# A change to a kernel

A Trainium2 kernel in raw Bass. Each change is traced through the code before it is run; then its result is given, and at the end why.

## The inputs

From the reference program:

~~~python
kernel_name = 'mk_cond_seq_d2_seqx_r4_9d95fd'
~~~

The reference program's inputs, by name, type and shape:

~~~text
x: float32 [8, 512, 256]
cond_1024: float32 [8, 256]
mask_BxS_bf1: bool [8, 512]
mask_BxS_bk0: bool [8, 512]
L0_cond_torus_dist: float32 [1, 512, 512]
L0_cond_ln1_g: float32 [256]
L0_cond_ln1_b: float32 [256]
L0_cond_Wqkv: float32 [256, 768]
L0_cond_Wout: float32 [256, 256]
L0_cond_torus_scale: float32 [16]
L0_cond_ln2_g: float32 [256]
L0_cond_ln2_b: float32 [256]
L0_cond_W1: float32 [256, 1024]
L0_cond_b1: float32 [1024]
L0_cond_W2: float32 [1024, 256]
L0_cond_b2: float32 [256]
L0_cond_Wt: float32 [256, 512]
L0_cond_bt: float32 [512]
L1_cond_qkv_w: float32 [256, 768]
L1_cond_proj_w: float32 [256, 256]
L1_cond_proj_b: float32 [256]
L1_cond_fc1_w: float32 [256, 1024]
L1_cond_fc1_b: float32 [1024]
L1_cond_fc2_w: float32 [1024, 256]
L1_cond_fc2_b: float32 [256]
L1_cond_ada1_w: float32 [256, 256]
L1_cond_ada1_b: float32 [256]
L1_cond_ada2_w: float32 [256, 1536]
L1_cond_ada2_b: float32 [1536]
~~~

## The kernel

This version passes the check below. Parts that the changes do not touch are left out, as marked.

~~~python
from contextlib import ExitStack
import concourse.bass as bass
from concourse import mybir
ALU = mybir.AluOpType
ACT = mybir.ActivationFunctionType
F32 = mybir.dt.float32
F32R = mybir.dt.float32r
U8 = mybir.dt.uint8
I32 = mybir.dt.int32
P = 128
EPS = 1e-5
PAD = 1e30
QUERY_SCALE = (-0.25, 0.25)
def build(nc, d, out):
    B, L, D = d["x"].shape
    H = d["L0_cond_torus_scale"].shape[0]
    F = d["L0_cond_W1"].shape[1]
    HD = D // H
    TT = L // P
    DC = D // P
    FCH = F // P
    HG = 4
    G = H // HG
# ... lines 24 to 27 left out
    KROWS = MASK_AT + 1
    UNITS = 2 * H
    HALF = L // 2
    GQ = 2 * G
# ... lines 32 to 34 left out
    PEAK_AT = KROWS
    ALL_ROWS = KROWS + 4
    ROWS_LOADED = 4 * 16
    STORED = 2 * len(TERMS) * 16
    N = 2 * B
    DENSE = 3
    assert HD == 16 and TT == 4 and DC == 2 and G == 4 and FCH == 8
    FIRST = {0: [("v", 0)], 1: [("v", 1)], 2: [("t3", 0), ("t3", 1)], 3: [("v", 2)], 4: [("v", 3)],
             5: [("wout", 0)], 6: [("wout", 1)], 8: [("t1", 0), ("wout", 2)], 9: [("t1", 1)], 10: [("wout", 3)],
             12: [("qk", 0)], 13: [("qk", 1)], 14: [("qk", 2)], 15: [("t2", 0)], 16: [("t2", 1)],
             18: [("up", 0), ("up", 1), ("up", 2), ("up", 3)], 19: [("qk", 3)],
             21: [("up", 4), ("up", 5), ("up", 6), ("up", 7)],
             25: [("down", 0)], 28: [("down", 1)], 31: [("down", 2)], 35: [("down", 3)]}
    AMID = (18, 21)
    AHEAD = {33: 0, 35: 1}
    STEPS = UNITS + 5
    FIRST_DOWN = {22: (0, 3), 23: (3, 4), 24: (4, 7), 25: (7, 10), 26: (10, 13), 27: (13, 14), 28: (14, 17), 29: (17, 20),
# ... lines 52 to 65 stand in the diff
           17: [("up", 0), ("up", 1)], 19: [("up", 2), ("up", 3)], 21: [("up", 4), ("up", 5)],
           23: [("up", 6), ("up", 7)], 26: [("down", 0)], 28: [("down", 1)], 30: [("down", 2)], 32: [("down", 3)]}
    ANY_DOWN = {25 + n: (4 * n, 4 * n + 4) for n in range(FCH)}
    ANY_NORM = {2: ("norm", 1), 8: ("stats", 0), 10: ("norm", 0)}
    ATTEND = 7
    OUT = 8
    TOKENS = 9
    DIVIDE = 10
    TURN = 2
    FRONT = ("t1", "qk")
    BACK = ("t3", "wout", "t2", "up", "down")
    def begun(n, u):
        return 0 < n < B and u in AHEAD.values()
    def amid(n, k):
        return n > 0 and k in AMID
    def bias_by_act(u):
        return u % 4 == 3
# ... lines 83 to 88 left out
    for second in (HEADS, ANY):
# ... lines 90 to 99 left out
    with ExitStack() as ctx:
        def sb(name, shape, dt=F32):
            return ctx.enter_context(nc.sbuf_tensor(name, shape, dt))
# ... lines 103 to 109 left out
        qk_rows = dram("qk_rows", (N, 2, H, HROWS, L))
        mod_rows = dram("mod_rows", (B, 4 * D))
        flags = dram("flags", (1, 1), I32)
        score = ctx.enter_context(nc.psum_tensor("score", [P, 2, L], F32))
        score_bank = [score[:, i, :] for i in range(2)]
# ... lines 115 to 128 left out
        scale = sb("scale", [P, H])
# ... lines 130 to 143 left out
        branches = [branch, shifted_rows(2)]
        feat_a = sb("feat_a", [P, 2, DC, L], F32R)
        feat_m = sb("feat_m", [P, 2, DC, L], F32R)
        qk_high = sb("qk_high", [P, 4, L], F32R)
        qk_low = sb("qk_low", [P, 4, L], F32R)
        q_rows = sb("q_rows", [ALL_ROWS, G, HG // 2, L], F32R)
        k_rows = sb("k_rows", [ALL_ROWS, 2, HG // 2, 2, L], F32R)
        v_ext = sb("v_ext", [P, TT, H, SLOT])
        bias = sb("bias", [P, 2, 2, L])
        no_bias = sb("no_bias", [P, L])
        probs = sb("probs", [P, RING, TT, HALF])
        head_probs = probs[:, :, 0:2, :].rearrange("p r a b -> p r (a b)")
        head_out = sb("head_out", [P, 2, HALF])
        all_out = head_out[:, :, :].rearrange("p a b -> p (a b)")
        inv_sum = sb("inv_sum", [P, TT, HG])
        attn = sb("attn", [P, TT, D])
        hidden = sb("hidden", [P, FCH, L])
# ... lines 161 to 167 stand in the diff
        mean_var = sb("mean_var", [P, 2, TT, 2])
        var_eps = sb("var_eps", [P, 2, TT])
        rstd = sb("rstd", [P, 2, TT])
        mask_row = sb("mask_row", [1, L], U8)
        mask_neg = sb("mask_neg", [1, L], F32R)
        mask_col = sb("mask_col", [P, TT], U8)
        mask_colf = sb("mask_colf", [P, TT])
        staged = probs[:, :, :, :].rearrange("p a b c -> p (a b c)")
        raw_qkv = staged[:, 0:6 * D].rearrange("p (c n) -> p c n", c=DC)
        raw_qkv_2 = [rows[:, :, :].rearrange("p a b -> p (a b)")[:, 0:3 * D] for rows in (x_norm, attn)]
        raw_out = [staged[:, 6 * D:8 * D].rearrange("p (c n) -> p c n", c=DC),
                   dist[:, 0, :].rearrange("p (c n) -> p c n", c=DC)]
        raw_up = [staged[:, 8 * D:16 * D].rearrange("p (c n) -> p c n", c=DC),
                  bias[:, :, :, :].rearrange("p c a b -> p c (a b)")]
        all_masks = sb("all_masks", [B, EARLY], U8)
        early_max = sb("early_max", [B, 1])
        early_any = sb("early_any", [1, 1])
# ... lines 185 to 190 left out
        ada1_col = sb("ada1_col", [P, DC])
        w_t = attn[:, :, :].rearrange("p a b -> p (a b)").rearrange("p (c n) -> p c n", c=DC)
        ada1 = x_res[:, 0:2, :]
        ada2 = hidden[:, 0:6, :].rearrange("p a b -> p (a b)").rearrange("p (c n) -> p c n", c=DC)
        ada = shifted[0:B, :, :, :].rearrange("p a b c -> p (a b c)")[:, 0:6 * D]
        mod_out = x_res[0:B, :, :].rearrange("p a b -> p (a b)")
        names = ("cond_loaded", "wqkv_loaded", "dist_loaded", "rest_loaded", "wout_loaded", "wup_loaded",
                 "down_loaded", "ada_loaded", "masks_loaded", "qkv_high", "out_high", "up_high",
                 "qkv_split", "out_split", "up_split", "pool_consts", "ones_set", "value_ones", "cond_ready", "tp_ready",
                 "ab_ready", "ab_step", "ada1_ready", "silu_ready", "ada_ready", "ada_step", "mod_ready",
                 "early_ready", "early_turned", "flag_step", "flag_ready", "mod_stored", "flag_stored",
                 "x_loaded", "res_loaded", "mask_loaded", "mask_ready", "col_loaded", "col_ready", "vmask_ready",
                 "mod_loaded", "halves_stored0", "halves_stored1", "base_free", "group0_loaded", "group1_loaded", "few0_loaded", "few1_loaded", "few2_loaded", "few3_loaded",
                 "scores_ready", "scores_used", "bias_ready", "act_bias_ready", "no_bias_set", "peak_ready",
                 "shifted_ready", "turned_ready", "probs_ready", "probs_used", "head_out_ready", "token_ready",
                 "inv_ready", "attn_ready", "dense_ready", "dense_used0", "dense_used1", "dense_used2",
                 "t1_high", "t2_high", "t3_high", "qk_high", "t1_low", "t2_low",
                 "stats_ready0", "stats_ready1", "mean_ready0", "mean_ready1", "var_ready0", "var_ready1",
                 "rstd_ready0", "rstd_ready1", "norm_ready0", "norm_ready1", "bias_added", "mid_ready",
                 "res_ready0", "res_ready1", "scaled", "y_ready", "y_stored", "scale_step", "row_ones", "peak_high",
                 "split_ready", "peak_turned", "peaks_ready", "peaks_loaded", "mean_minus", "norm_shift_ready", "normed",
                 "y_scaled", "y_done", "last_ready", "tile_stats0", "tile_stats1", "tile_mean0", "tile_mean1", "tile_var0",
                 "tile_var1", "tile_rstd0", "tile_rstd1")
        s = {name: sem(name) for name in names}
        def short(n):
            return n >= B and not chosen["any"]
        def key_slot(g):
            return slice(L - P * (g // 2 + 1), L - P * (g // 2))
        def few_loaded(eng, n, g):
            if n == B and g < 2:
                eng.wait_ge(s[f"group{g}_loaded"], ROWS_LOADED * (2 * B + 1))
            else:
                eng.wait_ge(s[f"few{g}_loaded"], ROWS_LOADED * (n - B + g // 2))
        def by_tiles(m, i):
            return short(m) and (i == 0 or m == N - 1)
        def tile_count(m, i, t):
            return TT * (m - B) * (1 - i) + t + 1
        def res_of(m):
            return res_rows[(m - B) % 2] if short(m) else x_res[:, :, :]
        def mod_of(m):
            return mods[(m - B) % 2] if short(m) else mod
# ... lines 232 to 242 left out
        def halves_ready(eng, name, n):
            if n < B and name != "t3":
# ... lines 245 to 266 left out
        def _(sp):
# ... lines 268 to 272 left out
            def x_free(m):
                if m < B:
                    sp.wait_ge(s["norm_ready0"], m + 1)
                else:
                    piece_ready(sp, ("t1", DC - 1), m)
# ... lines 278 to 290 left out
            def store_half(m, c):
                piece_read(sp, ("qk", c), m)
                heads = slice(H // 2 * (c // 2), H // 2 * (c // 2) + H // 2)
# ... lines 294 to 297 left out
            def load_few(m, g):
                sp.wait_ge(s[f"halves_stored{g // 2}"], STORED * (m + 1))
                sp.wait_ge(s["mask_ready"], m + 1)
                if m > B:
                    sp.wait_ge(s["turned_ready"], TILES * (m - 1) + TILES // G * (g + 1))
                loaded = s[f"few{g}_loaded"]
                heads = slice(HG * g, HG * (g + 1))
                sp.dma_start(q_rows[0:MASK_AT, g, :, :].bitcast(F32),
# ... lines 306 to 312 left out
            def load_group(m, g):
# ... lines 314 to 317 left out
                if m > 0 or g > 1:
                    sp.wait_ge(s["scores_ready"], TILES * m + TILES // G * (g - 1))
                loaded = s[f"group{g % 2}_loaded"]
                heads = slice(HG * g, HG * (g + 1))
                sp.dma_start(q_rows[0:MASK_AT, g % 2, :, :].bitcast(F32),
# ... lines 323 to 329 left out
            def next_mask(m):
                for g in range(G if short(m - 1) else 2):
# ... lines 332 to 353 left out
            def load_down(pre, down, up_b, down_b):
                load(w_down[:, :, :], d[pre + down].rearrange("(c p) n -> p c n", p=P), "down_loaded")
                load(up_bias[:, :], d[pre + up_b].rearrange("(c p) -> p c", p=P), "down_loaded")
                load(down_bias[:, :], d[pre + down_b].unsqueeze(0).broadcast_to([P, D]), "down_loaded")
            def prologue():
                with nc.allow_non_contiguous_dma(reason="small vectors laid on partitions"):
# ... lines 360 to 368 left out
                    load(scale[:, :], d["L0_cond_torus_scale"].unsqueeze(0).broadcast_to([P, H]), "dist_loaded")
# ... lines 370 to 394 left out
                for a in range(2):
                    for x in range(2):
                        at = PEAK_AT + 2 * a + x
                        sp.dma_start(k_rows[at:at + 1, :, :, a, :].bitcast(F32),
                                     q_rows[MASK_AT:KROWS, 0:2, :, :].bitcast(F32)).then_inc(s["row_ones"], 16)
            def short_turn(n):
# ... lines 401 to 428 left out
                if n == B:
                    store_y(B - 1)
                    piece_read(sp, ("up", FCH - 1), B - 1)
                    piece_read(sp, ("up", FCH - 2), B - 1)
                    piece_ready(sp, ("down", TT - 1), B - 1)
# ... lines 434 to 439 left out
            def turn(n):
# ... lines 441 to 455 left out
                if n == B - 1:
                    sp.wait_ge(s["y_stored"], 16 * (n - 1))
                    load(raw_qkv_2[0], d["L1_cond_qkv_w"][0:P, :], "wqkv_loaded")
                    piece_ready(sp, ("t3", DC - 1), n - 1)
# ... lines 460 to 489 left out
                if n == B:
                    store_y(B - 1)
                    piece_read(sp, ("up", FCH - 1), B - 1)
                    piece_read(sp, ("up", FCH - 2), B - 1)
                    piece_ready(sp, ("down", TT - 1), B - 1)
# ... lines 495 to 506 left out
        def _(pool):
            def inverse_std(m, i):
                if by_tiles(m, i):
                    for t in range(TT):
                        count = tile_count(m, i, t)
                        pool.wait_ge(s[f"tile_mean{i}"], count)
                        pool.tensor_scalar_add(var_eps[:, i, t:t + 1], mean_var[:, i, t, 1:2], EPS)\
                            .then_inc(s[f"tile_var{i}"], 1)
                        pool.wait_ge(s[f"tile_var{i}"], count)
# ... lines 516 to 524 left out
            def make_bias(n, u):
# ... lines 526 to 529 left out
                pool.tensor_scalar(bias[:, u % 2, :, :], dist[:, 2 * half:2 * half + 2, :], scale[:, h:h + 1], 0.0,
                                   ALU.mult, ALU.add).then_inc(s["bias_ready"], 1)
            def subtract_max(n, u):
                for i in range(2):
                    t = 2 * u + i
                    pool.wait_ge(s["scores_used"], TILES * n + t + 1)
                    ins = pool.tensor_scalar(shifted[:, u % 3, i, :], shifted[:, u % 3, i, :], -1.0,
                                             row_max[:, t % 6:t % 6 + 1], ALU.mult, ALU.add)
                ins.then_inc(s["shifted_ready"], 1)
            def mask(m):
                pool.wait_ge(s["mask_loaded"], 16 * m + 16)
                pad = -PAD if m < B else PAD
                pool.tensor_scalar(mask_neg[:, :], mask_row[:, :], pad, -pad,
                                   ALU.mult, ALU.add).then_inc(s["mask_ready"], 1)
                pool.wait_ge(s["mask_ready"], m + 1)
            def value_mask(m):
# ... lines 546 to 549 left out
                pool.tensor_copy(v_ext[:, :, :, HD], mask_colf[:, :].unsqueeze(2).broadcast_to([P, TT, H]))\
# ... lines 551 to 564 left out
            def prologue():
# ... lines 566 to 573 left out
                pool.memset(q_rows[MASK_AT:ALL_ROWS, :, :, :].bitcast(F32), 1.0).then_inc(s["ones_set"], 1)
# ... lines 575 to 589 left out
            def norm_offset(m):
                pool.tensor_scalar(minus_mean[:, :], mean_var[:, 1, :, 0], -1.0, 0.0, ALU.mult, ALU.add)\
                    .then_inc(s["mean_minus"], 1)
                pool.wait_ge(s["mean_minus"], m - B + 1)
                pool.tensor_tensor(norm_shift[:, :], minus_mean[:, :], rstd[:, 1, :], ALU.mult)\
                    .then_inc(s["norm_shift_ready"], 1)
                pool.wait_ge(s["norm_shift_ready"], m - B + 1)
            def finish_y(m):
                pool.wait_ge(s["normed"], m - B + 1)
                pool.tensor_tensor(x_norm[:, :, :], x_norm[:, :, :],
                                   mod_of(m)[:, 2:3, :].broadcast_to([P, TT, D]), ALU.mult).then_inc(s["y_scaled"], 1)
# ... lines 601 to 604 left out
            def short_turn(n):
                if n == B:
                    back(n - 1)
                else:
                    add_shift(n - 1, 0)
                    inverse_std(n - 1, 0)
                    piece_ready(pool, ("up", 0), n - 1)
# ... lines 612 to 651 left out
            def epilogue():
                if short(N - 1):
                    add_shift(N - 1, 0)
                    inverse_std(N - 1, 0)
                    piece_ready(pool, ("up", 0), N - 1)
# ... lines 657 to 663 left out
        def _(pe):
# ... lines 665 to 675 left out
            def down_chunks(m, first, last):
                for i, c in (divmod(x, FCH) for x in range(first, last)):
                    piece = ("down", i)
                    if i == 0 and c == 0:
                        for last_up in range(DENSE):
                            piece_read(pe, ("up", FCH - 1 - last_up), m)
# ... lines 682 to 688 left out
            def dense(piece, m):
                name, i = piece
                if name == "down":
# ... lines 692 to 696 left out
                if name == "t1":
# ... lines 698 to 701 left out
                elif name == "qk" and i == 0:
                    pe.wait_ge(s["qkv_split"], 1 if m < B else 1 + DC)
                    halves_ready(pe, "t1", m)
                elif name == "t3":
                    pe.wait_ge(s["attn_ready"], GQ * m + GQ)
                elif name == "wout" and i == 0:
                    pe.wait_ge(s["out_split"], part)
                    halves_ready(pe, "t3", m)
# ... lines 710 to 714 left out
                elif name == "up" and i == 0:
# ... lines 716 to 718 left out
                if name == "t1":
# ... lines 720 to 727 left out
                elif name == "t3":
                    mm = transposes(bank, attn, i)
                elif name == "wout":
# ... lines 731 to 744 left out
            def scores(n, u):
# ... lines 746 to 748 left out
                for i in range(2):
# ... lines 750 to 753 left out
                    pe.matmul(score_bank[t % 2], q_rows[0:KROWS, g % 2, j // 2, q0:q0 + P],
                              k_rows[0:KROWS, g % 2, j // 2, j % 2, :], start=True, stop=True).then_inc(s["scores_ready"], 1)
            def turn_unit(n, u):
                pe.wait_ge(s["shifted_ready"], UNITS * n + u + 1)
                for pair in range(2):
                    z = 2 * u + pair
                    if n > 0 or z > 1:
                        pe.wait_ge(s["probs_ready"], TILES * n + z - 1)
                    for kk in range(2):
                        kt = 2 * pair + kk
# ... lines 764 to 789 left out
            def pair_scores_of(n, q):
                g, pair = q // 2, q % 2
                if pair == 0:
                    few_loaded(pe, n, g)
                if q > 0 or n > B:
                    pe.wait_ge(s["peaks_ready"], H // 2 * (n - B) + q)
                else:
                    pe.wait_ge(s["scores_used"], TILES * B)
                for t in range(TT):
                    mm = pe.matmul(score[:, t // 2, HALF * (t % 2):HALF * (t % 2) + HALF],
                                   q_rows[0:KROWS, g, pair, P * t:P * t + P],
                                   k_rows[0:KROWS, g % 2, pair, :, key_slot(g)], start=True, stop=True)
                mm.then_inc(s["scores_ready"], 2 * TT)
            def turn_peaks(n, q):
                pe.wait_ge(s["split_ready"], H // 2 * (n - B) + q + 1)
                pe.transpose(score_bank[0][0:4 * TT, 0:P], split_peak[:, :].bitcast(F32), ident[:, :])\
                    .then_inc(s["peak_turned"], 1)
            def turned_scores_of(n, q):
                g, pair = q // 2, q % 2
                if n == B and q == 0:
                    pe.wait_ge(s["row_ones"], 64)
                pe.wait_ge(s["peaks_loaded"], 16 * (H // 2 * (n - B) + q + 1))
                for a in range(2):
                    h = 2 * q + a
                    pe.wait_ge(s["probs_ready"], TILES * n + (TT * (h - 1) if n > B or h > 0 else 0))
                    pe.matmul(turned_bank[a][:, :], k_rows[:, g % 2, pair, a, key_slot(g)], q_rows[:, g, pair, :],
                              start=True, stop=True).then_inc(s["turned_ready"], TT)
            def attend_heads(n, g):
                if g == 0:
                    piece_read(pe, ("v", TT - 1), n)
                    pe.wait_ge(s["vmask_ready"], n - B + 1)
                pe.wait_ge(s["probs_ready"], TILES * n + TT * HG * (g + 1))
                pe.wait_ge(s["attn_ready"], GQ * n + 2 * g)
                for j in range(HG):
                    mm = pe.matmul(pv_bank[SLOT * j:SLOT * j + SLOT, :], v_ext[:, TT - 1, HG * g + j, :],
                                   head_probs[:, (HG * g + j) % RING, :], start=True, stop=True,
                                   skip_group_check=True)
                mm.then_inc(s["probs_used"], 2)
            def heads_to_tokens(n, g):
                pe.wait_ge(s["head_out_ready"], GQ * n + 2 * g + 2)
                for t in range(TT):
                    mm = pe.transpose(pv_bank[:, P * t:P * t + P], all_out[:, P * t:P * t + P], ident[:, :])
                mm.then_inc(s["token_ready"], 2)
            def prologue():
# ... lines 834 to 844 left out
                for c in range(DC):
                    for k in range(DC):
                        mm = pe.matmul(pv_bank[:, B * c:B * c + B], ada1[:, k, P * c:P * c + P], cond_t[:, k, :],
                                       start=(k == 0), stop=(k == DC - 1))
                mm.then_inc(s["ada1_ready"], 1)
                pe.wait_ge(s["early_ready"], 1)
                pe.transpose(turned_bank[1][0:1, 0:B], early_max[:, :], ident[0:B, 0:B]).then_inc(s["early_turned"], 1)
                pe.wait_ge(s["silu_ready"], DC)
                for c in range(3):
                    for k in range(DC):
                        mm = pe.matmul((score_bank[0], score_bank[1], turned_bank[0])[c][0:B, :], u_t[:, k, :],
                                       ada2[:, k, L * c:L * c + L], start=(k == 0), stop=(k == DC - 1))
                    mm.then_inc(s["ada_ready"], 1)
                pe.wait_ge(s["ada_step"], 3)
                pe.wait_ge(s["flag_step"], 1)
                pe.wait_ge(s["value_ones"], 1)
                pe.wait_ge(s["ones_set"], 2)
# ... lines 862 to 887 stand in the diff
                    if k < UNITS and not begun(n, k) and not (n < B and amid(n, k - 1)):
                        scores(n, k)
                    if n + 1 < B and k in AHEAD:
                        scores(n + 1, AHEAD[k])
                    if k >= ATTEND and (k - ATTEND) % 4 == 0 and (k - ATTEND) // 4 < GQ:
                        attend(n, (k - ATTEND) // 4)
                    if TURN <= k < TURN + UNITS:
                        turn_unit(n, k - TURN)
                    if k >= TOKENS and (k - TOKENS) % 4 == 0:
                        to_tokens(n, (k - TOKENS) // 4)
                    for i, (piece, m) in enumerate(pieces(table, k, n)):
                        if n < B and amid(n, k) and i == 2:
                            scores(n, k + 1)
                        dense(piece, m)
                    if n > 0 and k in down:
                        down_chunks(n - 1, *down[k])
                for gq in range(GQ):
                    if TOKENS + 4 * gq >= STEPS:
                        to_tokens(n, gq)
            def epilogue():
                for piece, m in listed(ANY if chosen["any"] else HEADS, N):
# ... lines 909 to 912 left out
        def _(act):
# ... lines 914 to 919 left out
            def dense(piece, m):
                name, i = piece
                if name in ("wout", "down"):
# ... lines 923 to 925 left out
                if name in ("t1", "t2", "t3"):
                    high = (feat_a if name == "t1" else feat_m)[:, 0, i, :]
                    if m < B and name != "t3":
                        if name == "t1":
# ... lines 930 to 946 left out
                elif name == "v":
# ... lines 948 to 951 left out
                    act.activation(v_ext[:, i, :, 0:HD], bank[:, 0:D].rearrange("p (h e) -> p h e", h=H),
                                   ACT.Copy, scale=1.0 if m < B else mask_colf[:, i:i + 1])\
                        .then_inc(used(piece, m), 1)
                elif name == "up":
# ... lines 956 to 966 left out
            def exps(n, u):
# ... lines 968 to 971 left out
                for pair in range(2):
                    z = 2 * u + pair
                    act.wait_ge(s["turned_ready"], TILES * n + z + 1)
                    act.activation(probs[:, u % RING, 2 * pair:2 * pair + 2, :],
                                   turned_bank[z % 2][:, :].rearrange("p (a c) -> p a c", a=2), ACT.Exp)\
                        .then_inc(s["probs_ready"], 1)
            def take_out(n, gq):
                act.wait_ge(s["probs_used"], GQ * n + gq + 1)
                if n > 0 or gq > 1:
                    act.wait_ge(s["attn_ready"], GQ * n + gq - 1)
                act.activation(head_out[:, gq % 2, :], pv_bank[:, 0:HALF], ACT.Copy).then_inc(s["head_out_ready"], 1)
            def head_exp(n, h):
                if h == 0:
                    act.wait_ge(s["probs_used"], GQ * n)
                elif h >= RING and (h - RING) % HG == 0:
                    act.wait_ge(s["probs_used"], GQ * n + 2 * ((h - RING) // HG + 1))
                act.wait_ge(s["turned_ready"], TILES * n + TT * h + TT)
                act.activation(head_probs[:, h % RING, :], turned_bank[h % 2][:, :], ACT.Exp)\
                    .then_inc(s["probs_ready"], TT)
# ... lines 991 to 997 stand in the diff
                act.wait_ge(s["y_stored"], 16 * m)
                for t in range(TT):
                    ins = act.activation(x_norm[:, t, :], branches[1][:, t, :], ACT.Identity,
                                         scale=rstd[:, 1, t:t + 1], bias=norm_shift[:, t:t + 1])
                ins.then_inc(s["normed"], 1)
            def take_heads_out(n, g):
                act.wait_ge(s["probs_used"], GQ * n + 2 * g + 2)
                act.wait_ge(s["attn_ready"], GQ * n + 2 * g)
                act.activation(all_out, pv_bank[:, :], ACT.Copy).then_inc(s["head_out_ready"], 2)
            def prologue():
                act.wait_ge(s["cond_loaded"], 16 * 6)
                act.activation(cond_g[:, :, :], cond_t[:, :, :], ACT.Gelu_apprx_tanh).then_inc(s["cond_ready"], 1)
                take_high(w_qkv, raw_qkv, "wqkv_loaded", "qkv_high", 1)
                for piece, m in listed(FIRST, -1):
                    dense(piece, m)
                act.wait_ge(s["ada_loaded"], 16 * 4)
                act.wait_ge(s["ada1_ready"], 1)
                for c in range(DC):
                    act.activation(u_t[:, c, :], pv_bank[:, B * c:B * c + B], ACT.Silu,
                                   bias=ada1_col[:, c:c + 1]).then_inc(s["silu_ready"], 1)
                take_high(w_out, raw_out[0], "wout_loaded", "out_high", 1)
                take_high(w_up, raw_up[0], "wup_loaded", "up_high", 1)
                act.wait_ge(s["rest_loaded"], 48)
                act.wait_ge(s["dist_loaded"], 32)
                act.wait_ge(s["value_ones"], 1)
            def turn(n):
                if short(n):
                    for p in range(HEAD_STEPS):
                        for k in range(3 * p, 3 * p + 2):
                            for piece, m in pieces(HEADS, k, n):
# ... lines 1028 to 1040 stand in the diff
                            take_high(w_out, raw_out[1], "wout_loaded", "out_high", 2)
                        if n == B and p == HEAD_STEPS - 1:
                            take_high(w_up, raw_up[1], "wup_loaded", "up_high", 2)
                    return
                for k in range(STEPS):
                    if k >= OUT and (k - OUT) % 4 == 0:
                        take_out(n, (k - OUT) // 4)
                    for piece, m in pieces(FIRST if n < B else ANY, k, n):
                        dense(piece, m)
                    if 1 <= k <= UNITS:
                        exps(n, k - 1)
                    if n < B and k + 2 < UNITS and bias_by_act(k + 2):
                        make_bias(n, k + 2)
                    if n == B - 1 and k in (6, 7):
                        take_qkv_high(k - 6)
                    if n == B and k == 15:
                        piece_ready(act, ("wout", TT - 1), n - 1)
# ... lines 1058 to 1063 left out
            def epilogue():
                for piece, m in listed(ANY if chosen["any"] else HEADS, N):
                    dense(piece, m)
                    if piece == ("t3", DC - 1) and short(N - 1):
# ... lines 1068 to 1070 left out
        def _(dve):
# ... lines 1072 to 1087 left out
            def norm_apply(m, i, src):
                dve.wait_ge(s[f"rstd_ready{i}"], m + 1)
                for t in range(TT):
                    ins = dve.tensor_scalar(x_norm[:, t, :], src[:, t, :], mean_var[:, i, t, 0:1],
                                            rstd[:, i, t:t + 1], ALU.subtract, ALU.mult)
                ins.then_inc(s[f"norm_ready{i}"], 1)
            def modulate(m, i, tiles):
# ... lines 1095 to 1098 left out
                for t in tiles:
                    dve.scalar_tensor_tensor(out=x_norm[:, t, :], in0=branch[:, t, :], scalar=mean_var[:, i, t, 0:1],
                                             in1=mod[:, 2 * i, :], op0=ALU.subtract, op1=ALU.mult)\
# ... lines 1102 to 1105 left out
                for t in tiles:
                    dve.wait_ge(s["scaled"], 2 * TT * (m - B) + TT * i + t + 1)
                    ins = dve.scalar_tensor_tensor(out=out_t[:, t, :], in0=x_norm[:, t, :],
                                                   scalar=rstd[:, i, t:t + 1], in1=x_res[:, t, :],
                                                   op0=ALU.mult, op1=ALU.add)
# ... lines 1111 to 1120 left out
            def scale_tile(m, i, t):
# ... lines 1122 to 1124 left out
                dve.scalar_tensor_tensor(out=branches[i][:, t, :], in0=branches[i][:, t, :],
                                         scalar=mean_var[:, i, t, 0:1], in1=mod_of(m)[:, 2 * i, :],
                                         op0=ALU.subtract, op1=ALU.mult).then_inc(s["scaled"], 1)
            def add_tile(m, i, t):
# ... lines 1129 to 1133 left out
                dve.scalar_tensor_tensor(out=out_t[:, t, :], in0=branches[i][:, t, :], scalar=rstd[:, i, t:t + 1],
                                         in1=res_of(m)[:, t, :], op0=ALU.mult, op1=ALU.add).then_inc(s[done], 1)
# ... lines 1136 to 1138 left out
            def first_norm(what, i, m):
# ... lines 1140 to 1146 left out
                elif what == "stats":
                    last_tiles_read("wout", m)
                    norm_stats(m, 1, x_res)
                else:
                    if m + 2 < B:
                        piece_ready(dve, ("t1", DC - 1), m + 2)
# ... lines 1153 to 1155 left out
            def second_norm(what, i, m, tiles=range(TT)):
                if what == "stats":
                    last_tiles_read(("wout", "down")[i], m)
# ... lines 1159 to 1183 left out
            def dense(piece, m):
                name, i = piece
                bank = bank_of(piece, m)
                if name in ("t1", "t2", "t3"):
                    dve.wait_ge(s[name + "_high"], DC * m + i + 1)
                    feat = feat_a if name == "t1" else feat_m
                    if m < B and name != "t3":
# ... lines 1191 to 1195 left out
                elif name == "qk":
                    dve.wait_ge(s["qk_high"], 4 * m + i + 1)
                    dve.scalar_tensor_tensor(out=qk_low[:, i, :], in0=bank[:, :],
                                             scalar=QUERY_SCALE[m // B] if i % 2 == 0 else 1.0,
                                             in1=qk_high[:, i, :].bitcast(F32), op0=ALU.mult,
                                             op1=ALU.subtract).then_inc(used(piece, m), 1)
                elif name == "wout":
# ... lines 1203 to 1209 left out
                elif name == "down":
# ... lines 1211 to 1215 left out
                    if short(m) and i == 0:
                        dve.wait_ge(s["normed"], m - B)
# ... lines 1218 to 1222 left out
                    if i == TT - 1 and m < B:
                        last_tiles_read("down", m)
                        dve.sem_inc(s["y_ready"], 1)
            def shift_scores(n, u):
                for i in range(2):
# ... lines 1228 to 1234 left out
                    if n < B:
                        dve.tensor_tensor_reduce(shifted[:, u % 3, i, :], score_bank[t % 2], bias[:, u % 2, i, :],
                                                 1.0, 3.0e38, ALU.add, ALU.min, row_max[:, t % 6:t % 6 + 1])\
                            .then_inc(s["scores_used"], 1)
                    else:
                        dve.tensor_tensor_reduce(shifted[:, u % 3, i, :], score_bank[t % 2], no_bias[:, :],
# ... lines 1241 to 1249 left out
            def divide(n, gq):
                dve.wait_ge(s["token_ready"], GQ * n + gq + 1)
                if gq == 0 and n > 0:
                    piece_ready(dve, ("t3", DC - 1), n - 1)
# ... lines 1254 to 1257 left out
                for i in range(2):
                    ins = dve.tensor_tensor(attn[:, t0 + i, HG * HD * g:HG * HD * (g + 1)]
                                            .rearrange("p (j e) -> p j e", j=HG), heads[:, i, :, 0:HD],
                                            inv_sum[:, i, :].unsqueeze(2).broadcast_to([P, HG, HD]), ALU.mult)
                ins.then_inc(s["attn_ready"], 1)
            def peaks_of(n, q):
                count = H // 2 * (n - B) + q + 1
                dve.wait_ge(s["scores_ready"], TILES * n + 2 * TT * (q + 1))
                dve.tensor_reduce(row_max[:, :].rearrange("p (a t) -> p t a", a=2), pair_scores,
                                  mybir.AxisListType.X, ALU.max).then_inc(s["peak_ready"], 1)
                dve.wait_ge(s["peak_ready"], count)
                peak = row_max[:, :].rearrange("p (a t) -> p a t", a=2)
                parts = split_peak[:, :].rearrange("p (a x t) -> p a x t", a=2, x=2)
                dve.tensor_copy(parts[:, :, 0, :], peak).then_inc(s["peak_high"], 1)
                dve.wait_ge(s["peak_high"], count)
                dve.tensor_tensor(parts[:, :, 1, :], peak, parts[:, :, 0, :].bitcast(F32), ALU.subtract)\
                    .then_inc(s["split_ready"], 1)
# ... lines 1275 to 1283 stand in the diff
                if g == 0:
                    piece_ready(dve, ("t3", DC - 1), n - 1)
                heads = pv_bank[:, :].rearrange("p (t j e) -> p t j e", t=TT, e=SLOT)
                dve.reciprocal(inv_sum[:, :, :], heads[:, :, :, HD]).then_inc(s["inv_ready"], 2)
                dve.wait_ge(s["inv_ready"], GQ * n + 2 * g + 2)
                dve.tensor_tensor(attn[:, :, HG * HD * g:HG * HD * (g + 1)].rearrange("p t (j e) -> p t j e", j=HG),
                                  heads[:, :, :, 0:HD],
                                  inv_sum[:, :, :].unsqueeze(3).broadcast_to([P, TT, HG, HD]), ALU.mult)\
                    .then_inc(s["attn_ready"], 2)
            def prologue():
                dve.memset(v_ext[:, :, :, :], 0.0).then_inc(s["value_ones"], 1)
                dve.wait_ge(s["value_ones"], 1)
                dve.memset(v_ext[:, :, :, HD], 1.0).then_inc(s["value_ones"], 1)
                first_norm("stats", 0, 0)
                dve.wait_ge(s["cond_loaded"], 16 * 6)
                dve.wait_ge(s["tp_ready"], 1)
                dve.tensor_tensor(tp[:, :, :], token_bank[:, 0:4 * B].rearrange("p (c b) -> p c b", c=4),
                                  bt_col[:, :].unsqueeze(2).broadcast_to([P, 4, B]), ALU.add).then_inc(s["ab_step"], 1)
# ... lines 1302 to 1304 left out
                for x in range(2):
                    ins = dve.tensor_tensor(ab[:, x, :, :], tp[:, 0:2, :],
                                            ln1_gb[:, x, :].unsqueeze(2).broadcast_to([P, DC, B]), ALU.mult)
# ... lines 1308 to 1322 left out
                for c in range(3):
                    dve.wait_ge(s["ada_ready"], c + 1)
                    bank = (score_bank[0], score_bank[1], turned_bank[0])[c]
# ... lines 1326 to 1328 left out
                for i in range(2):
                    shift, factor, gate = (ada[:, (3 * i + x) * D:(3 * i + x + 1) * D] for x in range(3))
                    dve.scalar_tensor_tensor(out=mod_out[:, 2 * i * D:(2 * i + 1) * D], in0=factor, scalar=1.0,
                                             in1=gate, op0=ALU.add, op1=ALU.mult)
                    ins = dve.tensor_tensor(mod_out[:, (2 * i + 1) * D:(2 * i + 2) * D], shift, gate, ALU.mult)
# ... lines 1334 to 1338 left out
            def turn(n):
                if short(n):
                    for p in range(HEAD_STEPS):
                        if p == 2:
                            if n == B:
                                first_norm("norm", 1, n - 1)
                            else:
                                for t in range(TT):
                                    add_tile(n - 1, 0, t)
                        for piece, m in pieces(HEADS, 3 * p, n):
                            dense(piece, m)
                        if 2 <= p < 2 + H // 2:
                            peaks_of(n, p - 2)
                        for piece, m in pieces(HEADS, 3 * p + 1, n):
                            dense(piece, m)
                        if 2 <= p < 2 + H // 2:
                            take_peaks(n, p - 2)
                        for piece, m in pieces(HEADS, 3 * p + 2, n):
# ... lines 1357 to 1364 stand in the diff
                        take_low(w_up, raw_up[1], "up_high", "up_split", 2)
                    return
                if n == B:
                    dve.memset(no_bias[:, :], 0.0).then_inc(s["no_bias_set"], 1)
                    dve.wait_ge(s["no_bias_set"], 1)
                table = FIRST if n < B else ANY
                for k in range(STEPS):
                    if k >= DIVIDE and (k - DIVIDE) % 4 == 0:
                        divide(n, (k - DIVIDE) // 4)
                    if k < UNITS and not begun(n, k):
                        shift_scores(n, k)
                    if n + 1 < B and k in AHEAD:
                        shift_scores(n + 1, AHEAD[k])
                    for piece, m in pieces(table, k - 1, n):
                        dense(piece, m)
                    if n < B and k in FIRST_NORM:
                        what, ahead = FIRST_NORM[k]
# ... lines 1382 to 1402 left out
            def epilogue():
                if short(N - 1):
                    for piece, m in listed(HEADS, N):
                        dense(piece, m)
                        if piece == ("wout", TT - 1):
# ... lines 1408 to 1413 left out
                for piece, m in listed(ANY, N):
                    dense(piece, m)
                    if piece == ("wout", TT - 1):
# ... lines 1417 to 1440 left out
~~~

## The check

Each version is built for the chip and then run in the instruction-level simulator with its race detector on. The run must end, and the outputs must be finite and agree with the reference within bounds. A version can fail by a data race, a semaphore race, a deadlock, NaN or inf, wrong values, a read of memory that it has not written, or a refusal by the build. The simulator fills memory that was never written with NaN and refuses most reads of bytes that still belong to an earlier tile.

## Change 1, to the kernel above

~~~diff
--- before.py
+++ after.py
@@ -52,14 +52,15 @@
                   30: (20, 22), 31: (22, 24), 32: (24, 27), 33: (27, 28), 34: (28, 30), 35: (30, 32)}
     FIRST_NORM = {4: ("stats", 1), 6: ("norm", 1), 11: ("stats", -1), 13: ("norm", -1), 34: ("stats", 2)}
     ADD_BIAS = {18: 0, 19: 1, 21: 2, 22: 3}
-    HEADS = {0: [("v", 3), ("t3", 0), ("t3", 1)], 1: [("t1", 0), ("t1", 1)], 2: [("wout", 0), ("wout", 1)],
+    HEADS = {0: [("v", 3), ("t1", 0), ("t3", 0), ("t3", 1)], 1: [("t1", 1)], 2: [("wout", 0), ("wout", 1)],
              3: [("wout", 2), ("wout", 3), ("qk", 0)], 5: [("qk", 1)],
              6: [("qk", 2)], 7: [("t2", 0), ("t2", 1)], 8: [("qk", 3)],
-             10: [("up", 0), ("up", 1), ("up", 2), ("up", 3)], 13: [("up", 4), ("up", 5), ("up", 6), ("up", 7)],
-             19: [("down", 0)], 23: [("down", 1)], 28: [("down", 2)], 35: [("down", 3)]}
-    HEAD_STEPS = H // 2 + 4
-    HEADS_DOWN = {16: (0, 6), 19: (6, 10), 20: (10, 11), 22: (11, 14), 23: (14, 16), 25: (16, 20), 26: (20, 21),
-                  28: (21, 24), 29: (24, 25), 31: (25, 28), 34: (28, 29), 35: (29, 32)}
+             9: [("up", 0)], 10: [("up", 1), ("up", 2), ("up", 3)], 12: [("up", 4)], 13: [("up", 5), ("up", 6), ("up", 7)],
+             19: [("down", 0)], 23: [("down", 1)], 29: [("down", 2)], 39: [("down", 3)]}
+    HEAD_STEPS = H // 2 + 6
+    HEADS_DOWN = {15: (0, 1), 16: (1, 6), 18: (6, 7), 19: (7, 9), 20: (9, 10), 21: (10, 11), 22: (11, 15), 23: (15, 16),
+                  24: (16, 17), 25: (17, 18), 26: (18, 19), 27: (19, 20), 28: (20, 23), 29: (23, 24), 31: (24, 26),
+                  32: (26, 27), 35: (27, 29), 38: (29, 31), 39: (31, 32)}
     ANY = {0: [("v", 0), ("v", 1)], 1: [("t3", 0), ("t3", 1)], 2: [("v", 2), ("v", 3)], 3: [("t1", 0), ("t1", 1)],
            4: [("wout", 0)], 5: [("wout", 1)], 6: [("wout", 2)], 7: [("wout", 3)], 9: [("qk", 0)],
            11: [("qk", 1)], 12: [("qk", 2)], 13: [("qk", 3)], 14: [("t2", 0), ("t2", 1)],
@@ -161,7 +162,7 @@
         feat_tmp = hidden[:, FCH - DC:FCH, :]
         row_max = sb("row_max", [P, 2 * TT])
         split_peak = sb("split_peak", [P, 4 * TT], F32R)
-        peaks = sb("peaks", [4 * TT, P], F32R)
+        peaks = no_bias[0:4 * TT, :].rearrange("p (i q) -> p i q", q=P)
         minus_mean = sb("minus_mean", [P, TT])
         norm_shift = sb("norm_shift", [P, TT])
         stats = sb("stats", [P, 2, TT, 6])
@@ -862,26 +863,28 @@
             def turn(n):
                 if short(n):
                     for p in range(HEAD_STEPS):
-                        attended = p >= 5 and p % 2 == 1
-                        if 2 <= p < 2 + H // 2:
-                            pair_scores_of(n, p - 2)
+                        attended = 6 <= p < 6 + 2 * G and p % 2 == 0
                         for k in range(3 * p, 3 * p + 2):
+                            if k == 3 * p + 1 and 2 <= p < 2 + H // 2:
+                                pair_scores_of(n, p - 2)
                             for piece, m in pieces(HEADS, k, n):
                                 dense(piece, m)
                             if k in HEADS_DOWN:
                                 down_chunks(n - 1, *HEADS_DOWN[k])
                         if attended:
-                            attend_heads(n, (p - 5) // 2)
-                        if 3 <= p < 3 + H // 2:
-                            turned_scores_of(n, p - 3)
-                        if 2 <= p < 2 + H // 2:
+                            attend_heads(n, (p - 6) // 2)
+                        if 4 <= p < 4 + H // 2:
+                            turned_scores_of(n, p - 4)
+                        if 2 < p < 2 + H // 2:
                             turn_peaks(n, p - 2)
                         for piece, m in pieces(HEADS, 3 * p + 2, n):
                             dense(piece, m)
+                        if p == 2:
+                            turn_peaks(n, 0)
                         if 3 * p + 2 in HEADS_DOWN:
                             down_chunks(n - 1, *HEADS_DOWN[3 * p + 2])
                         if attended:
-                            heads_to_tokens(n, (p - 5) // 2)
+                            heads_to_tokens(n, (p - 6) // 2)
                     return
                 table, down = (FIRST, FIRST_DOWN) if n < B else (ANY, ANY_DOWN)
                 for k in range(STEPS):
@@ -991,7 +994,7 @@
             def load_peaks(n, q):
                 g, pair = q // 2, q % 2
                 act.wait_ge(s["peaks_ready"], H // 2 * (n - B) + q + 1)
-                act.dma_start(q_rows[PEAK_AT:ALL_ROWS, g, pair, :].bitcast(F32), peaks[:, :].bitcast(F32))\
+                act.dma_start(q_rows[PEAK_AT:ALL_ROWS, g, pair, :].bitcast(F32), peaks[:, q % 4, :])\
                     .then_inc(s["peaks_loaded"], 16)
             def normalize(m):
                 act.wait_ge(s["norm_shift_ready"], m - B + 1)
@@ -1028,13 +1031,13 @@
                                 dense(piece, m)
                         if p == 0 and n - 2 >= B:
                             normalize(n - 2)
-                        if p >= 5 and p % 2 == 1:
-                            take_heads_out(n, (p - 5) // 2)
+                        if 6 <= p < 6 + 2 * G and p % 2 == 0:
+                            take_heads_out(n, (p - 6) // 2)
+                        if 4 <= p < 4 + H // 2:
+                            for a in range(2):
+                                head_exp(n, 2 * (p - 4) + a)
                         if 2 <= p < 2 + H // 2:
                             load_peaks(n, p - 2)
-                        if 3 <= p < 3 + H // 2:
-                            for a in range(2):
-                                head_exp(n, 2 * (p - 3) + a)
                         for piece, m in pieces(HEADS, 3 * p + 2, n):
                             dense(piece, m)
                         if n == B and p == 6:
@@ -1275,9 +1278,9 @@
             def take_peaks(n, q):
                 count = H // 2 * (n - B) + q
                 dve.wait_ge(s["peak_turned"], count + 1)
-                if count > 0:
-                    dve.wait_ge(s["peaks_loaded"], 16 * count)
-                dve.tensor_scalar(peaks[:, :], score_bank[0][0:4 * TT, 0:P], -1.0, None, ALU.mult)\
+                if count > 3:
+                    dve.wait_ge(s["peaks_loaded"], 16 * (count - 3))
+                dve.tensor_scalar(peaks[:, q % 4, :].bitcast(F32R), score_bank[0][0:4 * TT, 0:P], -1.0, None, ALU.mult)\
                     .then_inc(s["peaks_ready"], 1)
             def divide_heads(n, g):
                 dve.wait_ge(s["token_ready"], GQ * n + 2 * g + 2)
@@ -1357,8 +1360,8 @@
                             dense(piece, m)
                         if p == 1 and n == B:
                             first_norm("stats", 1, n - 1)
-                        if p >= 5 and p % 2 == 1:
-                            divide_heads(n, (p - 5) // 2)
+                        if 6 <= p < 6 + 2 * G and p % 2 == 0:
+                            divide_heads(n, (p - 6) // 2)
                         if n == B and p == 6:
                             take_low(w_out, raw_out[1], "out_high", "out_split", 2)
                     if n == B:
~~~

### Trace

1. Hunks in order.
- HEADS: ("t1", 0) moves to k=0 between v3 and t3; up0 moves to 9, up4 to 12, down2 to 29, down3 to 39. HEAD_STEPS goes from 12 to 14 (H=16). HEADS_DOWN is re-cut.
- `peaks` becomes a four-slot view of rows 0..15 of `no_bias`.
- PE turn: pair scores move to just before the k=3p+1 pieces, attention moves to p=6,8,10,12, turned scores are at p-4, and turn_peaks(0) comes after the k=8 pieces.
- Act: `load_peaks` sends slot `q % 4`; head_exp is at p-4 and now precedes load_peaks; take_heads_out is at the even p.
- DVE: `take_peaks` waits `peaks_loaded` only for count > 3, at 16*(count-3), and writes slot q%4; divide_heads is at the even p.

2. HEADS_DOWN coverage. The ranges run 0-1-6-7-9-10-11-15-16-17-18-19-20-23-24-26-27-29-31-32, contiguous. down0 (chunks 0..7) ends in k=19 with (7, 9), and its piece is at 19. down1 ends with (15, 16) at 23, piece 23. down2 ends with (23, 24) at 29, piece 29. down3 ends with (31, 32) at 39, piece 39. The largest k is 41 with 14 steps, so 39 is visited at p=13. The first chunk at k=15 calls `piece_read(pe, ("up", FCH - 1 - last_up), m)`; Act reads up7 at k=13, p=4, ahead of its head_exp there. This closes.

3. Does moving t1_0 overwrite feat_a under v3? Act's t1 copy follows PE's t1_0 transposes, which come after v3's matmuls on PE; the Trainium skill (TensorE page) states that matmuls complete in program order. The exact wait is in left-out lines, as is SP's order for the x load that t1_0 needs; nothing printed opposes the move.

4. Does the view of `no_bias` have its own bytes? `no_bias` is [P, 512] F32, declared before `peaks`, and "p (i q)" with q=128 gives four slots. The other printed uses are the memset in DVE's long turn at n == B and shift_scores for n >= B, both reached only when the turn is not short. Each slot is written by take_peaks before load_peaks reads it, through `peaks_ready`. The output is bitcast to F32R; the DMA moves F32 to F32, with no cast. Legal on those lines.

5. Is there a cycle at p=2? PE: qk2, pair_scores(0), t2_0, t2_1, qk3, turn_peaks(0). DVE: qk2, peaks_of(0), t2_0, t2_1, take_peaks(0), qk3. Act: qk2, t2_0, t2_1, load_peaks(0), qk3. PE's qk3 reuses the dense bank of qk2 (three banks), and qk2 is consumed by DVE before peaks_of. PE therefore reaches turn_peaks(0), DVE then sets peaks_ready=1, Act proceeds. No cycle.

At p=3, up2 needs qk3's bank; DVE's qk3 comes after take_peaks(0), which can already finish. Clear.

6. Middle trip, p=6. PE: pair_scores(4) waits peaks_ready for q=3, set by DVE at p=5; attend_heads(0) waits heads 0..3, done by Act at p=4 and 5; turned_scores(2) waits load 2, issued by Act at p=4. Act: take_heads_out(0), then head_exp(4), head_exp(5), then load_peaks(4). heads_to_tokens(0) waits only the take that Act does first. The last trip of this kind is p=12 with g=3. turned_scores runs p=4..11. No cycle here either.

7. Are the score banks safe? turn_peaks(q) writes score_bank[0] after `split_ready` q+1, which follows the tensor_reduce reading pair_scores. pair_scores_of(q+1) waits `peaks_ready`, after take_peaks(q) read that bank. Both orders remain.

8. Which loads can be in flight together on `peaks_loaded`? Before the change, take_peaks(q) waited `peaks_loaded` at 16*count, and load_peaks(q) followed its peaks_ready; load q-1 was therefore complete before load q was issued, so a single transfer was in flight.

That wait now reads:
`if count > 3: dve.wait_ge(s["peaks_loaded"], 16 * (count - 3))`.
Trip n=B: take_peaks(0), (1), (2), (3) skip this wait. Act at p=2 issues load 0. At p=3 it has no head_exp and issues load 1 as soon as peaks_ready is 2. Is load 0 complete by then? peaks_ready 2 needs pair_scores(1) (peaks_ready 1), peaks_of(1), turn_peaks(1), take_peaks(1). None waits `peaks_loaded`. The two loads overlap with no order between them.

9. Who waits for an intermediate value? PE: `pe.wait_ge(s["peaks_loaded"], 16 * (H // 2 * (n - B) + q + 1))`. For q=0 the target is 16 at p=4. Before that wait, PE itself has done turn_peaks(1) at p=3, which lets load 1 be issued, and pair_scores(2) at p=4, which waits peaks_ready 2. Both loads may therefore be adding to the semaphore when 16 is tested.

The DMA page of the Trainium skill says exactly this: two DMAs in flight on one semaphore let the later one's engine completions satisfy the earlier one's count, and completion is not FIFO per issuing engine. The shapes are 16 rows of source to 4 rows of destination, so k is at most 4, and on HWDGE the other 12 increments of each load come at once: 12 + 12 = 24 passes 16 with neither load landed.

10. Does any later chain restore the order? At p=7 Act's head_exp(6) needs turned_scores(3), which waits for load 3; then load 5 is issued. Load 4 remains unordered against it. So two are in flight at each steady step, at p-3 and p-2. The wait for q=4 at PE p=8 (target 80) can be met in part by load 5. take_peaks(5)'s target of 32 is a further mid-stream wait on the same count.

Elsewhere the kernel splits such streams: `few0_loaded` to `few3_loaded`, `group0_loaded` and `group1_loaded`, `halves_stored0/1`. `peaks_loaded` stays a single name. The suspicion stands.

11. Consequence in data: a premature pass lets turned_scores(0) read q_rows[PEAK_AT:ALL_ROWS] while load 0 still writes it. The same defect would therefore also be an unordered access, but its root is the wait that increments of different DMAs can meet.

12. Weighing. Down chunk ranges, ring slots, attention order and the alias all close. The shared `peaks_loaded` count with two loads in flight is met at the first short turn, on every schedule. The remaining doubt is whether the checker treats same-queue transfers as ordered; the skill gives no such order. The forecast is a semaphore race.

Verdict before the run: it fails with a semaphore race (chance of passing: 33 in 100).

### Result

The version failed with a semaphore race.

~~~text
SemaphoreRace: PE (I-17958) waits for semaphore $197 peaks_loaded >= 16, which can be met by Activation (I-24376) (incremented it to 16) and also by Activation (I-24389) (incremented it to 32): on hardware the wait may pass after either.
~~~

## Trying a fix

Step 9 found this fault. PE's wait for `peaks_loaded` >= 16 is the q=0 wait of `turned_scores_of`; the Activation increments to 16 and 32 come from loads 0 and 1. Each `peaks` slot needs its own count, since slot reuse already orders its loads.

~~~diff
--- before.py
+++ after.py
@@ -210,5 +210,6 @@
                  "rstd_ready0", "rstd_ready1", "norm_ready0", "norm_ready1", "bias_added", "mid_ready",
                  "res_ready0", "res_ready1", "scaled", "y_ready", "y_stored", "scale_step", "row_ones", "peak_high",
-                 "split_ready", "peak_turned", "peaks_ready", "peaks_loaded", "mean_minus", "norm_shift_ready", "normed",
+                 "split_ready", "peak_turned", "peaks_ready", "peaks_loaded0", "peaks_loaded1", "peaks_loaded2",
+                 "peaks_loaded3", "mean_minus", "norm_shift_ready", "normed",
                  "y_scaled", "y_done", "last_ready", "tile_stats0", "tile_stats1", "tile_mean0", "tile_mean1", "tile_var0",
                  "tile_var1", "tile_rstd0", "tile_rstd1")
@@ -810,5 +811,5 @@
                 if n == B and q == 0:
                     pe.wait_ge(s["row_ones"], 64)
-                pe.wait_ge(s["peaks_loaded"], 16 * (H // 2 * (n - B) + q + 1))
+                pe.wait_ge(s[f"peaks_loaded{q % 4}"], 16 * ((H // 2 * (n - B) + q) // 4 + 1))
                 for a in range(2):
                     h = 2 * q + a
@@ -996,5 +997,5 @@
                 act.wait_ge(s["peaks_ready"], H // 2 * (n - B) + q + 1)
                 act.dma_start(q_rows[PEAK_AT:ALL_ROWS, g, pair, :].bitcast(F32), peaks[:, q % 4, :])\
-                    .then_inc(s["peaks_loaded"], 16)
+                    .then_inc(s[f"peaks_loaded{q % 4}"], 16)
             def normalize(m):
                 act.wait_ge(s["norm_shift_ready"], m - B + 1)
@@ -1280,5 +1281,5 @@
                 dve.wait_ge(s["peak_turned"], count + 1)
                 if count > 3:
-                    dve.wait_ge(s["peaks_loaded"], 16 * (count - 3))
+                    dve.wait_ge(s[f"peaks_loaded{q % 4}"], 16 * (count // 4))
                 dve.tensor_scalar(peaks[:, q % 4, :].bitcast(F32R), score_bank[0][0:4 * TT, 0:P], -1.0, None, ALU.mult)\
                     .then_inc(s["peaks_ready"], 1)
~~~

Each trip has eight loads, so `q % 4` and `count % 4` agree. Before load c is issued, `take_peaks` waits for load c-4 on the same semaphore, so every later increment follows the counted ones. Four loads may still overlap across slots. Three more semaphores are needed; number 197 in the message leaves likely room below 256. A left-out use of the old name, or a hidden fault in the moved schedule, remains possible but less likely. Chance of passing: 86 in 100.

The patched version passed the check.

The pass confirms that the four slot counts cure the fault, with the four slots and the new schedule kept; the patched version was not run on a chip. The price is three semaphores. The forecast's "Four loads may still overlap across slots" is false: from p = 4 on, `head_exp` comes before `load_peaks` and needs load q-2, so at most two overlap. No hunk was tested alone.

## Why change 1 failed

The deciding rule is in the DMA page of the Trainium skill and in the message: a wait is sound only if no increment that it does not count can stand in for one that it does. Before the change, `if count > 0` with `16 * count` made `take_peaks` wait for every earlier load, so one was in flight. A chip could be harmed (not run): `turned_scores_of` could read peak rows not yet landed.

The trace in hindsight. Steps 8 and 9 decided it, and they hold. Recomputed: 14 steps, the down ranges 0 to 32, targets 80 and 32, and 12 + 12 = 24 all agree.

Step 3 rests partly on left-out lines, and step 5 takes the bank rotation from a `bank_of` that is not printed. The result settles step 12's doubt: the checker does not treat transfers issued by Act as ordered for this wait. The premature read of step 11 has the same root, and the patched version lacks it. That version also keeps the `no_bias` alias and the new piece order, so these raise no objection in the simulator; on a chip they are not run.

To carry over. When a staging buffer grows from one slot to several and the wait that serialized its DMAs is loosened, check for each wait on their completion semaphore that every increment it does not count is ordered after the wait or after the increments that it counts. Where that fails, split the loads over several semaphores so that it holds on each, as one count per slot does here.
